# A change to a kernel

A Trainium2 kernel in raw Bass. Each change is traced through the code before it is run; then its result is given, and at the end why.

## The inputs

From the reference program:

~~~python
kernel_name = 'mk_adj_resnorm_d2_adj_r2_c49436'
_drawn_inputs = setup_inputs
def setup_inputs(seed: int=0):
    np.random.seed(seed)
    _w = jnp.asarray
    def _rec_inputs():
        import jax
        import jax.numpy as jnp
        _gk = jax.random.key(seed)
        x = -0.0005207 + 1.001 * jax.random.normal(jax.random.fold_in(_gk, 1), (4096, 128), jnp.float32)
        _w = (1.0 + jnp.arange(4096, dtype=jnp.float32)) ** (-0.5)
        _w = _w / _w.mean()
        _pij = jnp.clip(0.000488281 * _w[:, None] * _w[None, :], 0.0, 1.0)
        _a = jax.random.uniform(jax.random.fold_in(_gk, 2), (4096, 4096)) < _pij
        adj = _a.astype(jnp.int32)
        return (x, adj)
    x, adj = _rec_inputs()
    def _L0_gnn_setup():
        import jax, jax.numpy as jnp
        import numpy as np
        THETA = 0.5
        ALPHA = 0.2
        NEG_INF = -9000000000000000.0
        key = jax.random.key(seed)
        k1, k2, k3, k4, k5 = jax.random.split(key, 5)
        N, F_IN, F_OUT = (4096, 128, 128)
        h = jax.random.normal(k1, (N, F_IN), dtype=jnp.float32)
        adj = jax.random.randint(k2, (N, N), 0, 2, dtype=jnp.int32)
        cv_values = jax.random.uniform(k3, (N,), dtype=jnp.float32)
        g = 1.414
        bw = g * np.sqrt(6.0 / (F_IN + F_OUT))
        W = jax.random.uniform(k4, (F_IN, F_OUT), dtype=jnp.float32, minval=-bw, maxval=bw)
        ba = g * np.sqrt(6.0 / (2 * F_OUT + 1))
        a = jax.random.uniform(k5, (2 * F_OUT, 1), dtype=jnp.float32, minval=-ba, maxval=ba)
        return {'h': h, 'adj': adj, 'cv_values': cv_values, 'W': W, 'a': a}
    _L0_gnn_all = _L0_gnn_setup()
    _L0_gnn_in = {k: v for k, v in _L0_gnn_all.items() if k in ('cv_values', 'W', 'a')}
    del _L0_gnn_all
    def _L1_gnn_setup():
        import jax, jax.numpy as jnp
        import numpy as np
        N, D, H = (4096, 128, 128)
        KEEP_RATIO = 0.5
        TEMP = 1.0
        COS_EPS = 0.0001
        NEG = -9000000000000000.0
        def _cos_normalize(x):
            n = jnp.linalg.norm(x, axis=-1, keepdims=True)
            return x / jnp.maximum(n, COS_EPS)
        key = jax.random.key(seed)
        k1, k2, k3, k4 = jax.random.split(key, 4)
        features = jax.random.normal(k1, (N, D), dtype=jnp.float32)
        adj = jax.random.randint(k2, (N, N), 0, 2, dtype=jnp.int32)
        Wq = jax.random.normal(k3, (H, D), dtype=jnp.float32) * 0.001
        Wk = jax.random.normal(k4, (H, D), dtype=jnp.float32) * 0.001
        return {'features': features, 'adj': adj, 'Wq': Wq, 'Wk': Wk}
    _L1_gnn_all = _L1_gnn_setup()
    _L1_gnn_in = {k: v for k, v in _L1_gnn_all.items() if k in ('Wq', 'Wk')}
    del _L1_gnn_all
    return {'x': x, 'adj': adj, 'L0_gnn_cv_values': _L0_gnn_in['cv_values'], 'L0_gnn_W': _L0_gnn_in['W'], 'L0_gnn_a': _L0_gnn_in['a'], 'L1_gnn_Wq': _L1_gnn_in['Wq'], 'L1_gnn_Wk': _L1_gnn_in['Wk']}
def setup_inputs(seed=0):
    import zlib
    import numpy as np
    out = dict(_drawn_inputs(seed))
    spreads = {}
    factors = {}
    for name, (base, spread) in spreads.items():
        noise = np.random.default_rng([zlib.crc32(name.encode()), seed]).standard_normal(out[name].shape)
        drawn = base * np.exp(spread * noise) if base else spread * noise
        out[name] = jnp.asarray(drawn.astype(out[name].dtype))
    for name, factor in factors.items():
        out[name] = (out[name] * factor).astype(out[name].dtype)
    return out
~~~

## The kernel

This version passes the check below. Parts that the changes do not touch are left out, as marked.

~~~python
import concourse.bass as bass
from concourse import mybir
from contextlib import ExitStack
P = 128
ROWS = 512
SUBS = ROWS // P
CHUNK = 1024
THETA = 0.5
ALPHA = 0.2
NEG_INF = -9e15
EPS = 1e-5
COS_EPS = 1e-4
KEEP = 0.5
SPREAD = 60.0
EDGE = 255.0
QK_SCALE = 16.0
V_SCALE = 256.0
P_SHIFT = 5.0
LAG_0 = 3
LAG_1 = 2
NEWTON = 3
RSQRT_BITS = float(0x5F3759DF)
MASK_UP = 2.0 ** 64, 2.0 ** 63
MASK_STEP = 128.0
class Chain:
    def __init__(self, engine, sem, per):
        self.engine, self.sem, self.per, self.n, self.base = engine, sem, per, 0, 0
    def begin(self, turn):
        self.base, self.n = turn * self.per, 0
    def step(self, ins):
        ins.then_inc(self.sem, 1)
        self.n += 1
        assert self.n <= self.per
    def wait(self):
        self.engine.wait_ge(self.sem, self.base + self.n)
    def link(self, ins):
        self.step(ins)
        self.wait()
    def end(self):
        assert self.n == self.per, self.n
def build(nc, x, adj, cv, W, a, Wq, Wk, out, spread=SPREAD):
    fp32, fp16, i16, i32 = mybir.dt.float32, mybir.dt.float16, mybir.dt.int16, mybir.dt.int32
    u8 = mybir.dt.uint8
    ALU = mybir.AluOpType
    ACT = mybir.ActivationFunctionType
    AX = mybir.AxisListType.X
    N = x.shape[0]
    NT = N // P
    NB = N // ROWS
    QC = N // CHUNK
    UN = NT // 2
    UC = CHUNK // (2 * P)
    assert QC % 2 == 0 and NB % 2 == 0
    XG = NT // 4
    assert NB == 8
    def at(u):
        return u * UN // 16
    ctx = ExitStack()
    with ctx:
        def sb(name, shape, dt):
            return ctx.enter_context(nc.sbuf_tensor(name, shape, dt))
        def pb(name, shape, dt):
            return ctx.enter_context(nc.psum_tensor(name, shape, dt))
        def sem(name):
            return ctx.enter_context(nc.semaphore(name))
        XN = sb("x_rows", [P, NT, P], fp32)
        WH = sb("wh", [P, NT, P + 4], fp32)
        QK = sb("qk_t", [P, 4, N], fp16)
        VV = sb("v_parts", [P, 2, NT, P], fp16)
        RB = sb("r_rows", [P, N], fp32)
        STAGE = sb("stage", [P, 2, SUBS * CHUNK], i32)
        WORK = sb("work", [P, 6, 2 * ROWS], fp32)
        RN = sb("relu_more", [P, 2, 2 * ROWS], fp32)
        MK = sb("edges_out", [P, QC, UC * 2 * ROWS], u8)
        OS = sb("out_t", [P, ROWS], fp32)
        ON = sb("out_rows", [P, SUBS, P + 2], fp32)
        H = sb("h", [P, SUBS, P], fp32)
        MN = sb("h_neg", [P, SUBS, P], fp32)
        EX = sb("h_exp", [P, SUBS, P], fp32)
        Y = sb("y", [P, SUBS, P], fp32)
        X1T = sb("x1_t", [P, ROWS], fp32)
        QKR = sb("qk_rows", [P, 2 * SUBS, P], fp32)
        SQ = sb("squares", [P, 2 * SUBS, P], fp32)
        DG = sb("diagonal", [P, P], fp32)
        NR = sb("norms", [P, 3, 2 * SUBS], fp32)
        ident = sb("ident", [P, P], fp32)
        ident16 = sb("ident16", [P, P], fp16)
        ones = sb("ones", [P, P], fp32)
        WX = sb("w_ext", [P, P + 2], fp32)
        WT = sb("w_t", [P, 3, P], fp32)
        WL = sb("w_raw", [P, 2, P], fp32)
        A2 = sb("a_cols", [P, 2], fp32)
        WA1 = sb("wa1_wide", [P, P], fp32)
        SX = sb("x_sums", [P, XG + 1], fp32)
        SXW = sb("x_sum_wide", [P, P], fp32)
        MWH = sb("mean_wh", [P, P], fp32)
        BD = sb("col_factors", [P, 3, NT], fp32)
        G = sb("g_rows", [P, 2, NT], fp32)
        ST = sb("stats", [P, 5], fp32)
        ST5 = sb("stats_row", [5, 1], fp32)
        SD = sb("stats_diag", [5, 5], fp32)
        SG = sb("stats_all", [P, 5], fp32)
        FL = sb("flag_parts", [P, 4], fp32)
        SH = sb("shifts", [P, 3], fp32)
        SC = sb("exp_scales", [P, 4], fp32)
        FLAG = sb("flag", [P, 1], i32)
        PB = sb("p_shift", [P, 1], fp32)
        S4 = sb("small", [P, 4, SUBS], fp32)
        MV = sb("mean_var", [P, 3, SUBS], fp32)
        BS = sb("bn", [P, SUBS, 6], fp32)
        RS = sb("rstd", [P, 3, SUBS], fp32)
        XT = QK[:, 0:2, :].bitcast(fp32).rearrange("p a b -> p (a b)")
        T = pb("t_banks", [P, 2, 2, ROWS], fp32)
        X = pb("x_banks", [P, 4, ROWS], fp32)
        LOW = STAGE[:, :, :].bitcast(fp16).rearrange("p s (n w) -> p s n w", w=2)[:, :, :, 0]
        AT = T[:, :, :, :].bitcast(fp16).rearrange("p a b (h i) -> p (a b) h i", h=2)
        ML = STAGE[:, 0, :].bitcast(u8).rearrange("p (q n) -> p q n", q=QC)
        EDGES = nc.dram_tensor("edges_t", (NB * QC, P, UC * 2 * ROWS), u8, kind="Internal").ap()
        R = [WORK[:, 0, :], WORK[:, 1, :], RN[:, 0, :], RN[:, 1, :]]
        WM = WORK[:, 2:6, :]
        def tiles(ap):
            return ap.rearrange("p (c f) -> p c f", f=P)
        E0 = X[:, 3, :]
        QB = X[:, 2:4, :]
        ACC = X[:, 0:2, :].rearrange("p a (h n) -> p (a h) n", h=2)
        V0 = WH[:, :, 2:P + 3]
        F1 = [T[:, k // 2, k % 2, :] for k in range(4)] + [X[:, k, :] for k in range(4)]
        x_in = [sem(f"x_in{k}") for k in range(4)]
        w_in, a_in, cv_in = sem("w_in"), sem("a_in"), sem("cv_in")
        adj_in = [sem("adj_in0"), sem("adj_in1")]
        consts, id0 = sem("consts"), sem("id0")
        wt_psum, wt_ready, wa_psum, wa_ready = sem("wt_psum"), sem("wt_ready"), sem("wa_psum"), sem("wa_ready")
        xt_psum, xt_ready, wh_psum, wh_ready = sem("xt_psum"), sem("xt_ready"), sem("wh_psum"), sem("wh_ready")
        stats_ready, stats_psum, stats_diag = sem("stats_ready"), sem("stats_psum"), sem("stats_diag")
        stats_all, shifts_ready = sem("stats_all"), sem("shifts_ready")
        bd_ready, nb_ready, g_ready = sem("bd_ready"), sem("nb_ready"), sem("g_ready")
        f1_psum, r_ready = sem("f1_psum"), sem("r_ready")
        sx_part, sx_chain, sx_ready, mean_psum = sem("sx_part"), sem("sx_chain"), sem("sx_ready"), sem("mean_psum")
# ... lines 139 to 141 left out
        sp_seen = sem("sp_seen")
        mask_out = [sem(f"mask_out{q}") for q in range(QC)]
        mask_in = [sem(f"mask_in{q}") for q in range(QC)]
        w_ready, pv_done = sem("w_ready"), sem("pv_done")
        class Finish:
            def __init__(self, tag):
                self.os_ready = sem(f"os_ready{tag}")
                self.h_split = sem(f"h_split{tag}")
                self.ex_ready = sem(f"ex_ready{tag}")
                self.x1_ready = sem(f"x1_ready{tag}")
                self.x1t_psum = sem(f"x1t_psum{tag}")
                self.x1t_ready = sem(f"x1t_ready{tag}")
                self.qk_psum = sem(f"qk_psum{tag}")
                self.sq_ready = sem(f"sq_ready{tag}")
                self.normed = sem(f"normed{tag}")
                self.qkt_psum = sem(f"qkt_psum{tag}")
                self.qkt_seen = sem(f"qkt_seen{tag}")
                self.qk_high = sem(f"qk_high{tag}")
                self.qk_done = sem(f"qk_done{tag}")
                self.chain = sem(f"finish_chain{tag}")
                self.qk_chain = sem(f"qk_chain{tag}")
        fin, gen = Finish(""), Finish("_wide")
        def steps(part, n):
            for _ in range(n):
                next(part, None)
        def whole(part):
            for _ in part:
                pass
        def fin_act_exp(act, f, e):
            act.wait_ge(f.h_split, e + 1)
            nc.scalar.activation(EX[:, :, :], MN[:, :, :], ACT.Exp).then_inc(f.ex_ready, 1)
        def fin_act_x1t(act, f, e):
            act.wait_ge(f.x1t_psum, e + 1)
            nc.scalar.copy(X1T[:, :], E0).then_inc(f.x1t_ready, 1)
            nc.scalar.copy(XN[:, bass.ds(e * SUBS, SUBS), :], Y[:, :, :])
            nc.scalar.activation(VV[:, 0, bass.ds(e * SUBS, SUBS), 0:P - 1], Y[:, :, 0:P - 1], ACT.Copy, scale=V_SCALE)
        def fin_act_squares(act, f, e):
            act.wait_ge(f.qk_psum, e + 1)
            rows = QB.rearrange("p a n -> p (a n)")
            nc.scalar.copy(QKR[:, :, :].rearrange("p c f -> p (c f)"), rows)
            nc.scalar.activation(SQ[:, :, :].rearrange("p c f -> p (c f)"), rows, ACT.Square).then_inc(f.sq_ready, 1)
        def fin_act_high(act, f, e):
            act.wait_ge(f.qkt_psum, e + 1)
            act.sem_inc(f.qkt_seen, 1)
            nc.scalar.copy(QK[:, 0:4:2, bass.ds(e * ROWS, ROWS)], QB).then_inc(f.qk_high, 1)
        def fin_pe_x1t(pe, f, e):
            pe.wait_ge(f.x1_ready, e + 1)
            for c in range(SUBS):
                last = nc.tensor.transpose(E0[:, c * P:(c + 1) * P], Y[:, c, :], ident[:, :])
            last.then_inc(f.x1t_psum, 1)
        def fin_pe_qk(pe, f, e):
            pe.wait_ge(f.x1t_ready, e + 1)
            for c in range(SUBS):
                last = nc.tensor.matmul(QB[:, c // 2, c % 2 * 2 * P:(c % 2 + 1) * 2 * P],
                                        X1T[:, c * P:(c + 1) * P], WT[:, 1:3, :].rearrange("p k n -> p (k n)"),
                                        start=True, stop=True)
            last.then_inc(f.qk_psum, 1)
        def fin_pe_qkt(pe, f, e):
            pe.wait_ge(f.normed, e + 1)
            for c in range(SUBS):
                for w in range(2):
                    last = nc.tensor.transpose(QB[:, w, c * P:(c + 1) * P], QKR[:, 2 * c + w, :], ident[:, :])
            last.then_inc(f.qkt_psum, 1)
# ... lines 205 to 219 left out
        RSQRT_STEPS = 2 + 3 * NEWTON
        def rsqrt(ch, v, y, t):
            ch.step(nc.vector.tensor_scalar(t.bitcast(i32), v.bitcast(i32), 1, None, ALU.logical_shift_right))
            yield
            ch.wait()
            ch.step(nc.vector.tensor_scalar(y.bitcast(i32), t.bitcast(i32), -1.0, RSQRT_BITS, ALU.mult, ALU.add))
            for _ in range(NEWTON):
                yield
# ... lines 228 to 237 left out
        NORM_STEPS = 6 + RSQRT_STEPS
# ... lines 239 to 245 left out
            nc.vector.tensor_tensor(MV[:, 0, :], BS[:, :, 1], BS[:, :, 4], ALU.add)
            nc.vector.tensor_tensor(MV[:, 1, :], BS[:, :, 1], BS[:, :, 4], ALU.subtract)
            ch.step(nc.vector.tensor_tensor(MV[:, 2, :], BS[:, :, 2], BS[:, :, 5], ALU.add))
            yield
            ch.wait()
            nc.vector.tensor_scalar(MV[:, 0, :], MV[:, 0, :], 0.5, None, ALU.mult)
            ch.step(nc.vector.scalar_tensor_tensor(out=MV[:, 1, :], in0=MV[:, 1, :], scalar=P / 4, in1=MV[:, 1, :],
                                                   op0=ALU.mult, op1=ALU.mult))
            yield
            ch.wait()
            ch.step(nc.vector.tensor_tensor(MV[:, 1, :], MV[:, 1, :], MV[:, 2, :], ALU.add))
            yield
            ch.wait()
            ch.step(nc.vector.tensor_scalar(RS[:, 0, :], MV[:, 1, :], 1.0 / P, EPS, ALU.mult, ALU.add))
            yield
            ch.wait()
            yield from rsqrt(ch, RS[:, 0, :], RS[:, 1, :], RS[:, 2, :])
            for c in range(SUBS):
                last = nc.vector.tensor_scalar(Y[:, c, :], Y[:, c, :], MV[:, 0, c:c + 1], RS[:, 1, c:c + 1],
                                               ALU.subtract, ALU.mult)
            ch.step(last)
            yield
            ch.wait()
        QK_STEPS = 2 + RSQRT_STEPS
        def fin_dve_normed(dve, f, e, ch):
            ch.begin(e)
            dve.wait_ge(f.sq_ready, e + 1)
            ch.step(nc.vector.tensor_reduce(NR[:, 0, :], SQ[:, :, :], AX, ALU.add))
            nc.vector.scalar_tensor_tensor(out=VV[:, 1, bass.ds(e * SUBS, SUBS), 0:P - 1], in0=Y[:, :, 0:P - 1],
                                           scalar=V_SCALE, in1=VV[:, 0, bass.ds(e * SUBS, SUBS), 0:P - 1],
                                           op0=ALU.mult, op1=ALU.subtract)
            yield
            ch.wait()
            ch.step(nc.vector.tensor_scalar(NR[:, 0, :], NR[:, 0, :], COS_EPS * COS_EPS, None, ALU.max))
            yield
            ch.wait()
            yield from rsqrt(ch, NR[:, 0, :], NR[:, 1, :], NR[:, 2, :])
            for k in range(2 * SUBS):
                last = nc.vector.tensor_scalar(QKR[:, k, :], QKR[:, k, :], NR[:, 1, k:k + 1], QK_SCALE,
                                               ALU.mult, ALU.mult)
            last.then_inc(f.normed, 1)
            ch.end()
        def fin_dve_low(dve, f, e):
            dve.wait_ge(f.qk_high, e + 1)
            nc.vector.tensor_tensor(QK[:, 1:4:2, bass.ds(e * ROWS, ROWS)], QB,
                                    QK[:, 0:4:2, bass.ds(e * ROWS, ROWS)], ALU.subtract).then_inc(f.qk_done, 1)
            yield
        dve_chain = sem("dve_chain")
        def load_edges(sp, b, q):
            sp.dma_start(ML[:, q, :], EDGES[bass.ds(b * QC + q, 1), :, :].rearrange("a p n -> p (a n)"))\
                .then_inc(mask_in[q], 16)
        h_chain = sem("h_chain")
        with nc.Block() as block:
            @block.sync
            def _(sp):
                sp.dma_start(WX[:, 2:P + 2], W).then_inc(w_in, 16)
                sp.dma_start(WL[:, 0, :], Wq).then_inc(w_in, 16)
                sp.dma_start(WL[:, 1, :], Wk).then_inc(w_in, 16)
                for k in range(4):
                    t = slice(k * NT // 4, (k + 1) * NT // 4)
                    sp.dma_start(XN[:, t, :], x.rearrange("(t p) f -> p t f", p=P)[:, t, :]).then_inc(x_in[k], 16)
                    if k == 0:
                        with nc.allow_non_contiguous_dma(reason="two short vectors, once"):
                            sp.dma_start(A2[:, :], a.rearrange("(k p) o -> p (k o)", p=P)).then_inc(a_in, 16)
                            sp.dma_start(G[:, 0, :], cv.rearrange("(t p) -> p t", p=P)).then_inc(cv_in, 16)
                def load(b, q):
                    src = adj[bass.ds(b * ROWS, ROWS), q * CHUNK:(q + 1) * CHUNK]
                    sp.dma_start(STAGE[:, q % 2, :].rearrange("p (c j) -> p c j", j=CHUNK),
                                 src.rearrange("(c p) j -> p c j", p=P)).then_inc(adj_in[q % 2], 16)
                def keep_edges(b, q):
                    sp.wait_ge(mask_ready, (b * QC + q + 1) * UC)
                    sp.sem_inc(sp_seen, 1)
                    sp.dma_start(EDGES[bass.ds(b * QC + q, 1), :, :].rearrange("a p n -> p (a n)"), MK[:, q, :])\
                        .then_inc(mask_out[q], 16)
                def chunks(b, first):
                    for q in range(QC):
                        if not (first and q < 2):
                            sp.wait_ge(t_ready, (b * QC + q - 1) * UC)
                        load(b, q)
                        if q == QC - 1:
                            keep_edges(b, 0)
                        elif not first:
                            keep_edges(b - 1, q + 1)
                chunks(0, True)
                with sp.Fori(1, NB) as b:
                    chunks(b, False)
                keep_edges(NB - 1, 1)
                sp.wait_ge(t_ready, (NB * QC - 1) * UC)
                for q in range(QC):
                    sp.wait_ge(mask_out[q], 16)
                    load_edges(sp, 0, q)
                keep_edges(NB - 1, 2)
                keep_edges(NB - 1, 3)
            @block.gpsimd
            def _(pool):
                pool.memset(ident[:, :], 0.0).then_inc(id0, 1)
                pool.memset(ident16[:, :], 0.0).then_inc(id0, 1)
                pool.wait_ge(id0, 2)
                pool.affine_select(out=ident[:, :], in_=ident[:, :], compare_op=ALU.not_equal, fill=1.0,
                                   base=0, pattern=[[-1, P]], channel_multiplier=1).then_inc(consts, 1)
                pool.memset(ones[:, :], 1.0).then_inc(consts, 1)
                pool.affine_select(out=ident16[:, :], in_=ident16[:, :], compare_op=ALU.not_equal, fill=1.0,
                                   base=0, pattern=[[-1, P]], channel_multiplier=1).then_inc(consts, 1)
                pool.memset(PB[:, :], P_SHIFT).then_inc(consts, 1)
                pool.memset(VV[:, 0, :, P - 1:P], V_SCALE).then_inc(consts, 1)
                pool.memset(VV[:, 1, :, P - 1:P], 0.0).then_inc(consts, 1)
                pool.memset(WH[:, :, P + 2:P + 3], 1.0).then_inc(consts, 1)
                def edges(b, first):
                    for u in range(UN):
                        q = u // UC
                        if u % UC == 0 and not first:
                            pool.wait_ge(mask_out[q], 16 * b)
                        pool.wait_ge(w_ready, b * UN + u + 1)
                        pool.sem_inc(mask_seen, 1)
                        i = u % UC * 2 * ROWS
                        pool.tensor_scalar(MK[:, q, i:i + 2 * ROWS], WM[:, u % 4, :], MASK_UP[0], MASK_UP[1],
                                           ALU.mult, ALU.mult).then_inc(mask_ready, 1)
                edges(0, True)
                with pool.Fori(1, NB) as b:
                    edges(b, False)
            @block.scalar
            def _(act):
                for k in range(XG):
                    act.wait_ge(xt_psum, k + 1)
                    nc.scalar.copy(XT[:, k * ROWS:(k + 1) * ROWS], X[:, k % 2, :]).then_inc(xt_ready, 1)
                act.wait_ge(shifts_ready, 1)
                nc.scalar.activation(BD[:, 0, :], WH[:, :, 1], ACT.Exp, bias=SH[:, 0:1],
                                     scale=SC[:, 0:1]).then_inc(bd_ready, 1)
                nc.scalar.activation(BD[:, 2, :], WH[:, :, 1], ACT.Exp, bias=SH[:, 1:2],
                                     scale=SC[:, 1:2]).then_inc(bd_ready, 1)
                def rows_factor(k, bank):
                    act.wait_ge(f1_psum, k + 1)
                    nc.scalar.activation(RB[:, k * ROWS:(k + 1) * ROWS], bank, ACT.Exp,
                                         bias=SH[:, 2:3], scale=SC[:, 2:3]).then_inc(r_ready, 1)
                for k in range(5):
                    rows_factor(k, F1[k])
                act.wait_ge(nb_ready, 1)
                act.wait_ge(bd_ready, 2)
                act.wait_ge(r_ready, 1)
                def relu(b, u, first):
                    if not (first and u < 4):
                        act.wait_ge(w_ready, b * UN + u - 3)
                        act.sem_inc(r_free, 1)
                    for h in range(2):
                        jt = 2 * u + h
                        last = nc.scalar.activation(R[u % 4][:, h * ROWS:(h + 1) * ROWS],
                                                    RB[:, bass.ds(b * ROWS, ROWS)], ACT.Relu,
                                                    bias=BD[:, 1, jt:jt + 1], scale=BD[:, 2, jt:jt + 1])
                    last.then_inc(relu_ready, 1)
                def copy_out(e):
                    act.wait_ge(pv_done, (e + 1) * UN)
                    if not (isinstance(e, int) and e == 0):
                        act.wait_ge(fin.h_split, e)
                    nc.scalar.copy(ON[:, :, 0:P + 1], ACC[:, :, 0:P + 1]).then_inc(fin.os_ready, 1)
                def run_block(b, behind):
                    for u in range(UN):
                        relu(b, u, behind == 0)
                        if behind == 0 and 2 <= u < 5:
                            rows_factor(u + 3, F1[u + 3])
                        if behind == 0 and u == 5:
                            nc.scalar.activation(G[:, 1, :], G[:, 0, :], ACT.Exp, scale=SC[:, 3:4]).then_inc(g_ready, 1)
                        if behind == 0 and u == UN - 1:
                            act.wait_ge(r_ready, NB)
                        if u == at(0) and behind > 1:
                            fin_act_x1t(act, fin, b - 2)
                        if u == at(2) and behind > 1:
                            fin_act_squares(act, fin, b - 2)
                        if u == at(2) and behind > 0:
                            copy_out(b - 1)
                        if u == at(9) and behind > 0:
                            fin_act_exp(act, fin, b - 1)
                        if u == at(12) and behind > 1:
                            fin_act_high(act, fin, b - 2)
                run_block(0, 0)
                run_block(1, 1)
                with act.Fori(2, NB) as b:
                    run_block(b, 2)
                fin_act_x1t(act, fin, NB - 2)
                fin_act_squares(act, fin, NB - 2)
                copy_out(NB - 1)
            @block.vector
            def _(dve):
                own = [0]
                def link(ins):
                    own[0] += 1
                    ins.then_inc(dve_chain, 1)
                    dve.wait_ge(dve_chain, own[0])
                dve.wait_ge(wt_psum, 1)
                nc.vector.tensor_copy(WT[:, :, :], X[:, 3, 0:3 * P].rearrange("p (k n) -> p k n", n=P))\
                    .then_inc(wt_ready, 1)
                dve.wait_ge(wa_psum, 1)
                link(nc.vector.tensor_copy(WX[:, 0:2], X[:, 2, 0:2]))
                nc.vector.tensor_scalar(WA1[:, :], ones[:, :], WX[:, 0:1], None, ALU.mult).then_inc(wa_ready, 1)
                for k in range(NT // 2):
                    if k % 2 == 0:
                        dve.wait_ge(xt_ready, k // 2 + 1)
                        nc.vector.tensor_reduce(SX[:, k // 2:k // 2 + 1], XT[:, k // 2 * ROWS:(k // 2 + 1) * ROWS],
                                                AX, ALU.add).then_inc(sx_part, 1)
                    dve.wait_ge(wh_psum, k + 1)
                    nc.vector.tensor_copy(WH[:, 2 * k:2 * k + 2, 0:P + 2], T[:, k // 2 % 2, k % 2, :]
                                          .rearrange("p (h n) -> p h n", h=2)[:, :, 0:P + 2]).then_inc(wh_ready, 1)
                dve.wait_ge(wh_ready, NT // 2)
                dve.wait_ge(cv_in, 16)
                nc.vector.tensor_reduce(ST[:, 4:5], G[:, 0, :], AX, ALU.max, apply_absolute_value=True)
                nc.vector.tensor_reduce(ST[:, 0:1], WH[:, :, 0], AX, ALU.max)
                nc.vector.tensor_reduce(ST[:, 1:2], WH[:, :, 1], AX, ALU.max)
                nc.vector.tensor_reduce(ST[:, 2:3], WH[:, :, 0], AX, ALU.min)
                link(nc.vector.tensor_reduce(ST[:, 3:4], WH[:, :, 1], AX, ALU.min))
                nc.vector.tensor_scalar(ST[:, 2:4], ST[:, 2:4], -1.0, None, ALU.mult).then_inc(stats_ready, 1)
                dve.wait_ge(stats_psum, 1)
                link(nc.vector.reduce_max(ST5[:, :], X[0:5, 2, 0:P], AX))
                nc.vector.tensor_scalar(SD[:, :], ident[0:5, 0:5], ST5[:, 0:1], None, ALU.mult).then_inc(stats_diag, 1)
                dve.wait_ge(stats_psum, 2)
                nc.vector.tensor_copy(SG[:, :], X[:, 3, 0:5]).then_inc(stats_all, 1)
                dve.wait_ge(stats_all, 1)
                nc.vector.tensor_tensor(FL[:, 0:1], SG[:, 1:2], SG[:, 3:4], ALU.add)
                nc.vector.tensor_tensor(FL[:, 1:2], SG[:, 0:1], SG[:, 1:2], ALU.add)
                nc.vector.tensor_tensor(FL[:, 2:3], SG[:, 2:3], SG[:, 1:2], ALU.subtract)
                link(nc.vector.tensor_copy(FL[:, 3:4], SG[:, 4:5]))
                link(nc.vector.reduce_max(FL[:, 0:1], FL[:, :], AX))
                nc.vector.tensor_scalar(FLAG[:, :], FL[:, 0:1], spread, None, ALU.is_gt)
                for k, factor in enumerate((1.0, ALPHA, ALPHA - 1.0, THETA)):
                    last = nc.vector.tensor_scalar(SC[:, k:k + 1], FL[:, 0:1], spread, factor, ALU.is_le, ALU.mult)
                link(last)
                nc.vector.tensor_scalar(SH[:, 0:2], SC[:, 0:2], SG[:, 1:2], -1.0, ALU.mult, ALU.mult)
                nc.vector.tensor_tensor(SH[:, 2:3], SC[:, 2:3], SG[:, 1:2], ALU.mult).then_inc(shifts_ready, 1)
                dve.wait_ge(bd_ready, 1)
                nc.vector.tensor_scalar(BD[:, 1, :], BD[:, 0, :], -1.0, None, ALU.mult).then_inc(nb_ready, 1)
                def mean():
                    dve.wait_ge(sx_part, XG)
                    nc.vector.tensor_reduce(SX[:, XG:XG + 1], SX[:, 0:XG], AX, ALU.add).then_inc(sx_chain, 1)
                    yield
                    dve.wait_ge(sx_chain, 1)
                    nc.vector.tensor_scalar(SXW[:, :], ones[:, :], SX[:, XG:XG + 1], None, ALU.mult).then_inc(sx_ready, 1)
                    for _ in range(24):
                        yield
                    dve.wait_ge(mean_psum, 1)
                    nc.vector.tensor_scalar(MWH[:, :], X[:, 3, 0:P], 1.0 / N, None, ALU.mult).then_inc(sx_chain, 1)
                    dve.wait_ge(sx_chain, 2)
                    dve.wait_ge(g_ready, 1)
                def unit(b, u, first, parts):
# ... lines 487 to 492 left out
                    for h in range(2):
                        jt = 2 * u + h
                        last = nc.vector.scalar_tensor_tensor(
                            out=WM[:, u % 4, h * ROWS:(h + 1) * ROWS], in0=R[u % 4][:, h * ROWS:(h + 1) * ROWS],
                            scalar=BD[:, 0, jt:jt + 1], in1=AT[:, u % 4, h, :].bitcast(i16), op0=ALU.add, op1=ALU.mult)
                        if h == 1:
# ... lines 499 to 538 left out
                def rows(e):
                    yield from head(e)
                    for _ in range(4):
                        yield
                    yield from fin_dve_x1(dve, fin, e, xc)
# ... lines 544 to 565 left out
            def _(pe):
# ... lines 567 to 571 left out
                def x_t(k):
                    if k % 2 == 0:
                        pe.wait_ge(x_in[k // 2], 16)
                    if k >= 2:
                        pe.wait_ge(xt_ready, k - 1)
                    for c in range(4):
                        last = nc.tensor.transpose(X[:, k % 2, c * P:(c + 1) * P], XN[:, 4 * k + c, :], ident[:, :])
                    last.then_inc(xt_psum, 1)
                def x_w(k):
                    if k % 2 == 0:
                        pe.wait_ge(xt_ready, k // 2 + 1)
                    if k >= 4:
                        pe.wait_ge(wh_ready, k - 3)
                    for h in range(2):
                        last = nc.tensor.matmul(T[:, k // 2 % 2, k % 2, h * 256:h * 256 + P + 2],
                                                XT[:, (2 * k + h) * P:(2 * k + h + 1) * P], WX[:, 0:P + 2],
                                                start=True, stop=True)
                    last.then_inc(wh_psum, 1)
                def spread_f1(k):
                    nc.tensor.matmul(F1[k], WA1[:, :], XT[:, k * ROWS:(k + 1) * ROWS],
                                     start=True, stop=True).then_inc(f1_psum, 1)
# ... lines 593 to 616 left out
                def transposes(b, u, first):
                    g = b * UN + u
                    q = u // UC
                    if u % UC == 0:
                        pe.wait_ge(adj_in[q % 2], 16 * (b * (QC // 2) + q // 2 + 1))
                    if not (first and u < 4):
                        pe.wait_ge(w_ready, g - 3)
# ... lines 624 to 629 left out
                def sums(b, u, first):
# ... lines 631 to 635 left out
                    pe.wait_ge(w_ready, b * UN + u + 1)
                    for h in range(2):
                        jt = 2 * u + h
                        for c in range(SUBS):
                            i = h * ROWS + c * P
                            last = nc.tensor.matmul(ACC[:, c, 0:P + 1], WM[:, u % 4, i:i + P], V0[:, jt, :],
                                                    start=(jt == 0 and c % 2 == 0), stop=(jt == NT - 1),
                                                    skip_group_check=True)
                    last.then_inc(pv_done, 1)
                def run_block(b, behind):
                    for u in range(UN):
                        if u != LAG_0 + 1:
                            transposes(b, u, behind == 0)
                        if u == LAG_0:
                            transposes(b, u + 1, behind == 0)
                        if u >= LAG_0:
                            sums(b, u - LAG_0, behind == 0)
                        elif behind > 0:
                            sums(b - 1, UN + u - LAG_0, behind == 1)
                        if u == at(9) and behind == 0:
                            pe.wait_ge(r_ready, NB)
                            pe.wait_ge(sx_ready, 1)
                            nc.tensor.matmul(X[:, 3, 0:P], SXW[:, :], WX[:, 2:P + 2], start=True, stop=True)\
                                .then_inc(mean_psum, 1)
                        if u == at(0) and behind > 1:
                            pe.wait_ge(fin.qk_done, b - 1)
                            fin_pe_x1t(pe, fin, b - 2)
                        if u == at(1) and behind > 1:
                            fin_pe_qk(pe, fin, b - 2)
                        if u == at(11) and behind > 1:
                            fin_pe_qkt(pe, fin, b - 2)
                run_block(0, 0)
                run_block(1, 1)
                with pe.Fori(2, NB) as b:
                    run_block(b, 2)
                pe.wait_ge(fin.qk_done, NB - 1)
                fin_pe_x1t(pe, fin, NB - 2)
                sums(NB - 1, UN - 3, False)
                fin_pe_qk(pe, fin, NB - 2)
                for u in range(UN - 2, UN):
                    sums(NB - 1, u, False)
        wide_in, rows_in, rows_free = sem("wide_in"), sem("rows_in"), sem("rows_free")
        f2_diag, f2_psum, f2_copied = sem("f2_diag"), sem("f2_psum"), sem("f2_copied")
        att_ready, p_ready, pt_psum, pt_copied = sem("att_ready"), sem("p_ready"), sem("pt_psum"), sem("pt_copied")
        hp_psum, hp_read = sem("hp_psum"), sem("hp_read")
        wide_chain, tile_chain = sem("wide_chain"), sem("tile_chain")
        F2B = MK[:, :, :].bitcast(fp32).rearrange("p q n -> p (q n)")
        AR = STAGE[:, 1, 0:N]
        PR = WORK[:, :, :].rearrange("p a b -> p (a b)")[:, 0:N]
        PT = RB
        with nc.Block() as block:
            @block.sync
            def _(sp):
                wide = sp.value_load(FLAG[0:1, 0:1], min_val=0, max_val=1)
                with sp.If(wide > 0):
                    with sp.Fori(0, NB) as e:
                        for c in range(SUBS):
                            sp.wait_ge(rows_free, e * SUBS + c + 1)
                            sp.dma_start(AR, adj[bass.ds(e * ROWS + c * P, P), :]).then_inc(rows_in, 16)
            @block.scalar
            def _(act):
                wide = act.value_load(FLAG[0:1, 0:1], min_val=0, max_val=1)
                def rows(e):
                        for c in range(SUBS):
                            act.wait_ge(att_ready, e * SUBS + c + 1)
                            nc.scalar.activation(PR, PT[:, :], ACT.Exp, bias=S4[:, 0, 0:1],
                                                 accum_out=S4[:, 1, 0:1]).then_inc(p_ready, 1)
                            for k in range(NT // 4):
                                act.wait_ge(pt_psum, (e * SUBS + c) * (NT // 4) + k + 1)
                                if k == 0:
                                    act.wait_ge(p_ready, e * SUBS + c + 1)
                                nc.scalar.copy(PT[:, k * ROWS:(k + 1) * ROWS], T[:, k // 2 % 2, k % 2, :])\
                                    .then_inc(pt_copied, 1)
                with act.If(wide > 0):
                    with act.Fori(0, NB - 1) as e:
                        rows(e)
                        fin_act_exp(act, gen, e)
                        fin_act_x1t(act, gen, e)
                        fin_act_squares(act, gen, e)
                        fin_act_high(act, gen, e)
                    rows(NB - 1)
            @block.vector
            def _(dve):
                wide = dve.value_load(FLAG[0:1, 0:1], min_val=0, max_val=1)
                wc, tc = Chain(dve, wide_chain, 1), Chain(dve, tile_chain, 8)
                xc = Chain(dve, gen.chain, X1_STEPS)
                qc = Chain(dve, gen.qk_chain, QK_STEPS)
                def rows(e):
                        for c in range(SUBS):
                            t = e * SUBS + c
                            tc.begin(t)
                            tc.step(nc.vector.tensor_scalar(S4[:, 2, 0:1], G[:, 0, bass.ds(t, 1)], THETA, None, ALU.mult))
                            tc.link(nc.vector.tensor_scalar(PR, F2B, WH[:, bass.ds(t, 1), 0:1]
                                                            .rearrange("p a b -> p (a b)"), None, ALU.add))
                            tc.link(nc.vector.scalar_tensor_tensor(out=PR, in0=PR, scalar=ALPHA, in1=PR,
                                                                   op0=ALU.mult, op1=ALU.max))
                            tc.link(nc.vector.tensor_scalar(PR, PR, S4[:, 2, 0:1], None, ALU.add))
                            dve.wait_ge(rows_in, 16 * (t + 1))
                            nc.vector.tensor_scalar(PT[:, :], AR, -1.0, -NEG_INF, ALU.add, ALU.mult)
                            tc.link(nc.vector.tensor_tensor(PR, PR, AR, ALU.mult))
                            tc.link(nc.vector.tensor_tensor(PT[:, :], PT[:, :], PR, ALU.add))
                            tc.link(nc.vector.reduce_max(S4[:, 3, 0:1], PT[:, :], AX))
                            nc.vector.tensor_scalar(S4[:, 0, 0:1], S4[:, 3, 0:1], -1.0, None, ALU.mult)\
                                .then_inc(att_ready, 1)
                            dve.sem_inc(rows_free, 1)
                            dve.wait_ge(hp_psum, t + 1)
                            tc.link(nc.vector.reciprocal(S4[:, 2, 1:2], S4[:, 1, 0:1]))
                            nc.vector.tensor_scalar(H[:, c, :], X[:, 3, 0:P], S4[:, 2, 1:2], None, ALU.mult)\
                                .then_inc(hp_read, 1)
                            tc.end()
                        dve.wait_ge(hp_read, (e + 1) * SUBS)
                        nc.vector.tensor_scalar(MN[:, :, :].rearrange("p c f -> p (c f)"),
                                                H[:, :, :].rearrange("p c f -> p (c f)"), 0.0, None, ALU.min)\
                            .then_inc(gen.h_split, 1)
                with dve.If(wide > 0):
                    for t in range(NT):
                        dve.wait_ge(f2_psum, t)
                        nc.vector.tensor_scalar(DG[:, :], ident[:, :], WH[:, t, 1:2], None, ALU.mult)\
                            .then_inc(f2_diag, 1)
                        dve.wait_ge(f2_psum, t + 1)
                        nc.vector.tensor_copy(F2B[:, t * P:(t + 1) * P], X[:, 3, 0:P]).then_inc(f2_copied, 1)
                    dve.wait_ge(f2_copied, NT)
                    dve.sem_inc(rows_free, 1)
                    with dve.Fori(0, NB - 1) as e:
                        rows(e)
                        dve.wait_ge(wide_in, 16 * (e + 1))
                        whole(fin_dve_x1(dve, gen, e, xc))
                        whole(fin_dve_normed(dve, gen, e, qc))
                        whole(fin_dve_low(dve, gen, e))
                    rows(NB - 1)
            @block.gpsimd
            def _(pool):
                wide = pool.value_load(FLAG[0:1, 0:1], min_val=0, max_val=1)
                with pool.If(wide > 0):
                    with pool.Fori(0, NB - 1) as e:
                        pool.dma_start(XN[:, bass.ds(e * SUBS, SUBS), :],
                                       x[bass.ds(e * ROWS, ROWS), :].rearrange("(c p) f -> p c f", p=P))\
                            .then_inc(wide_in, 16)
                        pool.wait_ge(wide_in, 16 * (e + 1))
            @block.tensor
            def _(pe):
                wide = pe.value_load(FLAG[0:1, 0:1], min_val=0, max_val=1)
                def rows(e):
                        for c in range(SUBS):
                            t = e * SUBS + c
                            pe.wait_ge(p_ready, t + 1)
                            for k in range(NT // 4):
                                if k >= 4:
                                    pe.wait_ge(pt_copied, t * (NT // 4) + k - 3)
                                for n in range(4):
                                    j = 4 * k + n
                                    last = nc.tensor.transpose(T[:, k // 2 % 2, k % 2, n * P:(n + 1) * P],
                                                               PR[:, j * P:(j + 1) * P], ident[:, :])
                                last.then_inc(pt_psum, 1)
                            pe.wait_ge(pt_copied, (t + 1) * (NT // 4))
                            for j in range(NT):
                                last = nc.tensor.matmul(X[:, 3, 0:P], PT[:, j * P:(j + 1) * P], WH[:, j, 2:P + 2],
                                                        start=(j == 0), stop=(j == NT - 1))
                            last.then_inc(hp_psum, 1)
                with pe.If(wide > 0):
                    for t in range(NT):
                        pe.wait_ge(f2_diag, t + 1)
                        pe.wait_ge(f2_copied, t)
                        nc.tensor.matmul(X[:, 3, 0:P], ones[:, :], DG[:, :], start=True, stop=True)\
                            .then_inc(f2_psum, 1)
                    pe.wait_ge(f2_copied, NT)
                    with pe.Fori(0, NB - 1) as e:
                        rows(e)
                        fin_pe_x1t(pe, gen, e)
                        fin_pe_qk(pe, gen, e)
                        fin_pe_qkt(pe, gen, e)
                    rows(NB - 1)
        primed, seeded = sem("primed"), sem("seeded")
        s_ready, exp_done, hi_done, split_done = sem("s_ready"), sem("exp_done"), sem("hi_done"), sem("split_done")
        pv2_done, os2_ready, prop_psum, y_ready = sem("pv2_done"), sem("os2_ready"), sem("prop_psum"), sem("y_ready")
        out_done, out_chain = sem("out_done"), sem("out_chain")
        P32 = WORK[:, 0:2, :]
        PH = WORK[:, 2:4, :].bitcast(fp16).rearrange("p a (s n) -> p (a s) n", s=2)
        PL = WORK[:, 4:6, :].bitcast(fp16).rearrange("p a (s n) -> p (a s) n", s=2)
        with nc.Block() as block:
            @block.sync
            def _(sp):
                def store(e):
                    sp.wait_ge(y_ready, e + 1)
                    sp.dma_start(out[bass.ds(e * ROWS, ROWS), :].rearrange("(c p) f -> p c f", p=P),
                                 Y[:, :, :]).then_inc(out_done, 16)
                def chunks(b, old):
                    for q in range(QC):
                        sp.wait_ge(mask_out[q], 16 * NB)
                        sp.wait_ge(seeded, (b - 1) * UN + (q + 1) * UC)
                        sp.sem_inc(sp_seen, 1)
                        load_edges(sp, b, q)
                    if old:
                        store(b - 2)
                chunks(1, False)
                with sp.Fori(2, NB) as b:
                    chunks(b, True)
                store(NB - 2)
                store(NB - 1)
                sp.wait_ge(out_done, 16 * NB)
            @block.scalar
            def _(act):
                def seed(b, u):
                    q, i = u // UC, u % UC * 2 * ROWS
                    if u % UC == 0:
                        act.wait_ge(mask_in[q], 16 * (b + 1))
                    nc.scalar.activation(T[:, u % 2, :, :].rearrange("p h i -> p (h i)"), ML[:, q, i:i + 2 * ROWS],
                                         ACT.Copy, scale=MASK_STEP, bias=-EDGE * MASK_STEP).then_inc(seeded, 1)
                def unit(b, u, first, last):
                    g = b * UN + u
                    act.wait_ge(s_ready, g + 1)
                    if not (first and u < 2):
                        act.wait_ge(split_done, g - 1)
                    nc.scalar.activation(P32[:, u % 2, :], T[:, u % 2, :, :].rearrange("p h i -> p (h i)"), ACT.Exp,
                                         scale=1.0 / (QK_SCALE * QK_SCALE), bias=PB[:, 0:1]).then_inc(exp_done, 1)
                    act.wait_ge(exp_done, g + 1)
                    if u + 2 < UN:
                        seed(b, u + 2)
                    elif not last:
                        seed(b + 1, u + 2 - UN)
                def copy_out(e, k):
                    act.wait_ge(pv2_done, (e + 1) * UN)
                    nc.scalar.copy(OS[:, :], X[:, k, :]).then_inc(os2_ready, 1)
                def rest(u):
                    if u == 0:
                        fin_act_high(act, fin, NB - 2)
                    if u == at(6):
                        fin_act_x1t(act, fin, NB - 1)
                    if u == at(7):
                        fin_act_squares(act, fin, NB - 1)
                    if u == at(12):
                        fin_act_high(act, fin, NB - 1)
                def pair(bb, first, last):
                    for k in range(2):
                        b = 2 * bb + k
                        for u in range(UN):
                            if first and k == 0:
                                rest(u)
                            unit(b, u, first and k == 0, last and k == 1)
                            if u == at(2) and not (first and k == 0):
                                copy_out(b - 1, 1 - k)
# ... lines 877 to 888 left out
                def unit(b, u, first, part, n):
                    g = b * UN + u
                    dve.wait_ge(exp_done, g + 1)
                    if not (first and u < 4):
                        dve.wait_ge(pv2_done, g - 3)
                    nc.vector.tensor_copy(PH[:, u % 4, :], P32[:, u % 2, :]).then_inc(hi_done, 1)
                    steps(part, n)
                    dve.wait_ge(hi_done, g + 1)
                    nc.vector.tensor_tensor(PL[:, u % 4, :], P32[:, u % 2, :], PH[:, u % 4, :], ALU.subtract)\
                        .then_inc(split_done, 1)
                    steps(part, n)
# ... lines 900 to 981 left out
                def sums(b, u, k, first):
                    if u == 0 and not first:
                        pe.wait_ge(os2_ready, b - 1)
                    pe.wait_ge(split_done, b * UN + u + 1)
                    for h in range(2):
                        jt = 2 * u + h
                        i = slice(h * ROWS, (h + 1) * ROWS)
                        nc.tensor.matmul(X[:, k, :], VV[:, 0, jt, :], PH[:, u % 4, i], start=(jt == 0), stop=False)
                        nc.tensor.matmul(X[:, k, :], VV[:, 0, jt, :], PL[:, u % 4, i], start=False, stop=False)
                        last = nc.tensor.matmul(X[:, k, :], VV[:, 1, jt, :], PH[:, u % 4, i], start=False,
                                                stop=(jt == NT - 1))
                    last.then_inc(pv2_done, 1)
                def head(e):
                    pe.wait_ge(os2_ready, e + 1)
                    for c in range(SUBS):
                        last = nc.tensor.transpose(E0[:, c * P:(c + 1) * P], OS[:, c * P:(c + 1) * P], ident[:, :])
                    last.then_inc(prop_psum, 1)
                def rest(u):
                    if u == 0:
                        fin_pe_qkt(pe, fin, NB - 2)
                    if u == at(6):
                        pe.wait_ge(fin.qk_done, NB)
                        fin_pe_x1t(pe, fin, NB - 1)
                    if u == at(7):
                        fin_pe_qk(pe, fin, NB - 1)
                    if u == at(12):
                        fin_pe_qkt(pe, fin, NB - 1)
# ... lines 1009 to 1032 left out
_INS = ['x', 'adj', 'L0_gnn_cv_values', 'L0_gnn_W', 'L0_gnn_a', 'L1_gnn_Wq', 'L1_gnn_Wk']
def kernel(**inputs):
# ... lines 1035 to 1040 left out
    for name in _INS:
        a = _np.ascontiguousarray(inputs[name])
        arrays[f"in_{name}_dram"] = a
        args.append(nc.dram_tensor(f"in_{name}_dram", a.shape, _mybir.dt.from_np(a.dtype), kind="ExternalInput").ap())
    out = nc.dram_tensor("out_0_dram", inputs["x"].shape, _mybir.dt.float32, kind="ExternalOutput").ap()
# ... lines 1046 to 1049 left out
~~~

## The check

Each version is built for the chip and then run in the instruction-level simulator with its race detector on. The run must end, and the outputs must be finite and agree with the reference within bounds. A version can fail by a data race, a semaphore race, a deadlock, NaN or inf, wrong values, a read of memory that it has not written, or a refusal by the build. The simulator fills memory that was never written with NaN and refuses most reads of bytes that still belong to an earlier tile. The race detector takes semaphore waits and drains, with what follows from them, as order. Queue order serves between TensorE's matmuls and transposes, except in the row-tile case below; on another engine it does not order a compute instruction's write after an earlier compute instruction's read, whatever the distance. It also counts as data races, when nothing orders them, two engines on one PSUM bank and 32-partition quadrant, reads included; two matmuls from different row tiles of one tiling mode into one bank and quadrant; and two Pool instructions in which different Q7 cores both read or both write the same 16 partitions, the cores being counted from each operand's start partition. A wait on an engine's compute instruction covers its earlier compute instructions. Most reads of SBUF or PSUM bytes last written under another tensor's name are refused, padding included.

## Change 1, to the kernel above

~~~diff
--- before.py
+++ after.py
@@ -11,7 +11,7 @@
 EPS = 1e-5
 COS_EPS = 1e-4
 KEEP = 0.5
-SPREAD = 60.0
+SPREAD = 1.0
 EDGE = 255.0
 QK_SCALE = 16.0
 V_SCALE = 256.0
~~~

### Trace

1. The diff has one hunk. `SPREAD` goes from 60.0 to 1.0, and it becomes the default of `spread` in `build`. It is used in `FLAG` (`spread, None, ALU.is_gt`) and in the four `SC` columns (`spread, factor, ALU.is_le, ALU.mult`). No shape, tag or semaphore is edited, but `FLAG` chooses the `If(wide > 0)` branches of the second block.

2. Which way does the flag go? `FL[:, 0:1]` starts as `SG[:, 1:2] + SG[:, 3:4]`, the range of f2. W is uniform within 0.2165 and `a` within about 0.216. Wh then has a deviation near 1.4 and f2 near 2, so over 4096 rows the range is above 10. That is below 60 and above 1, so `FLAG` becomes 1. All five engines enter the wide branch.

3. Does the first block stay finite? Every `SC` column is 0, so `SH` is 0, and `BD[:, 0]`, `BD[:, 2]` and `RB` are exp(0) = 1. `R` is relu(1 - 1) = 0, and `WM` is 1 times the integer edge. `MK` takes 2^64 * 2^63 = 1.7e38, which is finite in fp32, so the mask still marks edges. Uniform weights give finite sums. The end of the chain (`head`, `finish`) is partly left out.

4. Are the wide values right? `PT` = (adj - 1) * 9e15 plus `PR*AR`. A row without edges has maximum -9e15 and gives exp(0) = 1 everywhere, a uniform average. Other rows give an ordinary softmax; `accum_out` holds its sum, and `reciprocal` normalises the product. Values close on the printed lines.

5. Do the semaphore counts of the wide tile agree? `tc` steps: THETA, add f1, leaky, add, mask product, add, maximum, reciprocal, which makes 8 and matches `Chain(dve, tile_chain, 8)`. `rows_free` starts with one increment and gains one per tile, against `e * SUBS + c + 1`: tile 0 needs 1, tile 31 needs 32. `pt_copied` reaches 8(t+1) before the matmuls. No cycle appears.

6. Are `PR`, `PT` and bank `X[:, 3]` ordered? DVE waits `hp_psum, t + 1` before rewriting `PR` or `PT`. The next tile's matmul into `X[:, 3]` follows `p_ready`, which follows `att_ready`, a DVE instruction later than the `H` read. These close. `XN` is reloaded under `wide_in`, before `fin_dve_x1` (its body left out).

7. Does `AR` meet the early mask load? `load_edges(sp, 0, q)` may still be landing in `ML`, which is `STAGE[:, 0, :]`. `AR` is `STAGE[:, 1, 0:N]`, so the bytes are disjoint.

8. Who still uses the bytes of `F2B`? `F2B = MK[:, :, :].bitcast(fp32)` spans all of `MK`: 4 × 4096 bytes per partition, 4096 fp32. Tiles 0-7 cover q = 0, tiles 16-23 q = 2, tiles 24-31 q = 3. The readers are the DMAs of `keep_edges`: `sp.dma_start(EDGES[...], MK[:, q, :]).then_inc(mask_out[q], 16)`. The last two are `keep_edges(NB - 1, 2)` and `keep_edges(NB - 1, 3)`, the final lines of SP's first block.

9. Who waits for them? Pool waits `mask_out[q], 16 * b` with b at most 7, so 112, which is the seventh transfer. SP waits only 16 before `load_edges(sp, 0, q)`. The full 128 is awaited at `sp.wait_ge(mask_out[q], 16 * NB)`, in the third block. So for every q the eighth transfer is open when the second block starts.

10. Does the wide branch close it? DVE's first writes are `DG`, then `nc.vector.tensor_copy(F2B[:, t * P:(t + 1) * P], X[:, 3, 0:P])`. Its waits are `f2_psum, t` and `f2_psum, t + 1`; PE waits on `f2_diag` and `f2_copied`. None leads back to `mask_out`. SP in that branch waits only `rows_free`. The Trainium skill says of DMA that the ordering available is the completion semaphore: only the full increment shows completion. Issue on SP is not completion. A block boundary between engines would order their instructions, not this SP transfer still reading SBUF.

11. The end of DVE's first block is left out and might hold a wait; no printed line shows one. In the former version `F2B` was never written, because `FLAG` was 0, so that version did not exercise this hazard. If the overwrite happened early it would also spoil `EDGES` for block 7, but the unordered pair comes first.

12. Ranking: the unordered DMA read of `MK` against the DVE write of `F2B` is the foremost fault on the printed lines. Wrong values would come later, in the third block. The doubt is the hidden tail and what the block's end awaits. The forecast is a data race.

Verdict before the run: it fails with a data race (chance of passing: 39 in 100).

### Result

The version failed with a data race.

~~~text
RaceCondition: Single-core race (core 0)
WRITE(edges_out) without proper synchronization with prior op READ(edges_out) that updates mask_out0 to 128, but this WRITE only waited on mask_out0 >= 112. The prior op is SDMA packets on HWDGE queue of SP (qSPDynamicHW) engines 0,1,2,3,4,5,6,7,8,9,10,11,12,13,14,15 (#69 on engine 0).
Prior Instruction I-154 :  SP DMACopy out=[dt.uint8@edges_t_set:R[SP_tmp_152][[4096, 128], [1, 4096]], R64[SP_bcreg1_lo:SP_bcreg1_hi]] in=[dt.uint8@edges_out_set:[[16384, 128], [1, 4096]], R64[SP_bcreg1_lo:SP_bcreg1_hi]] queue=qSPDynamicHW mode=Copy oob_is_err=True cce_op=AluOpType.bypass single_packet=False ant_dge_precooked=True  update:S[mask_out0]+=16
Current Instruction I-2913 : DVE TensorCopy wait:S[f2_psum]>=1 out=[dt.float32@edges_out_set:[[4096, 128], [1, 128]]] in=[dt.float32@x_banks_set+1536:[[2048, 128], [1, 128]]]  update:S[f2_copied]++1
~~~

## Trying a fix

Steps 8 to 10 found it: I-154 is a `keep_edges` read of `edges_out` taking `mask_out0` to 128, and I-2913 the first `F2B` copy, which inherits only Pool's 112. A repair can make DVE await 128 on all four `mask_out` semaphores before its first copy.

~~~diff
--- before.py
+++ after.py
@@ -749,4 +749,6 @@
                             .then_inc(gen.h_split, 1)
                 with dve.If(wide > 0):
+                    for q in range(QC):
+                        dve.wait_ge(mask_out[q], 16 * NB)
                     for t in range(NT):
                         dve.wait_ge(f2_psum, t)
~~~

Each `mask_out[q]` gets eight transfers of 16, all issued in SP's first block, so 128 is reachable without DVE and the new waits close no cycle. No increment follows 128, so no semaphore race arises. The early `load_edges` transfers touch only `ML` and stay apart from `AR`. The remaining risk is the wide branch itself, which the former version did not enter, and left-out tails; its printed counts agree. Chance of passing: 82 in 100.

The patched version passed the check.

The run confirms that `dve.wait_ge(mask_out[q], 16 * NB)` cures the reported race with the wide branch kept; it was not run on a chip. Each write now follows the last reads. It orders more than the first copy needs: `F2B` tile 0 needs only q = 0, yet waits for all four. The forecast's "reachable without DVE" is false: `keep_edges` awaits `mask_ready`, Pool awaits `w_ready`, and DVE's first block, which writes `WM`, supplies that; the increment itself stands in left-out lines, so this part is inferred. Its second block is not needed.

## Why change 1 failed

The deciding rule is the check's, that semaphore waits make order. The Trainium skill's page on DMA agrees: the full increment shows that a transfer's data has landed, so a count one transfer short leaves the last read of `MK` open. The same lines stood in the passing kernel, protected because `FLAG` was 0 and `F2B` was never written. On a chip nothing printed would stop DVE overwriting edge bytes still to be copied to `EDGES`; whether timing would hit it is not run.

The trace in hindsight. The forecast of a data race was right, and steps 8 to 10 decided it. Step 11 left open whether the end of DVE's first block held a wait; the message settles that doubt, since DVE is credited with 112 only, and the block boundary added no order for the transfer. The spoiled `EDGES` of step 11 would be the same fault's consequence, and the patched version's waits remove it. Its pass also supports the closings of steps 3 to 7 on these inputs, in the simulator.

To carry over. When a change switches on a branch that earlier runs skipped, check every buffer the branch writes, under whatever name, for DMAs still reading or writing it, and compare the semaphore value awaited with the count at the last transfer that touches those bytes.
